# A change to a kernel

A Trainium2 kernel in raw Bass. Each change is traced through the code before it is run; then its result is given, and at the end why.

## The inputs

From the reference program:

~~~python
kernel_name = 'mk_gnn_resnorm_d2_gnn_r64_e0b596'
~~~

The reference program's inputs, by name, type and shape:

~~~text
x: float32 [100000, 32]
src: int32 [25000]
dst: int32 [25000]
edge_attr_16: float32 [25000, 16]
L0_gnn_drone_feat: float32 [64, 16]
L0_gnn_node_W: float32 [64, 32]
L0_gnn_node_b: float32 [64]
L0_gnn_drone_W: float32 [64, 16]
L0_gnn_drone_b: float32 [64]
L0_gnn_convW0: float32 [256, 64]
L0_gnn_att_src0: float32 [4, 64]
L0_gnn_att_dst0: float32 [4, 64]
L0_gnn_convb0: float32 [64]
L0_gnn_ln_g0: float32 [64]
L0_gnn_ln_b0: float32 [64]
L0_gnn_convW1: float32 [256, 64]
L0_gnn_att_src1: float32 [4, 64]
L0_gnn_att_dst1: float32 [4, 64]
L0_gnn_convb1: float32 [64]
L0_gnn_ln_g1: float32 [64]
L0_gnn_ln_b1: float32 [64]
L0_gnn_out_W: float32 [32, 64]
L0_gnn_out_b: float32 [32]
L1_gnn_W_bond: float32 [16, 1024]
L1_gnn_b_bond: float32 [1024]
L1_gnn_W_ih: float32 [96, 32]
L1_gnn_W_hh: float32 [96, 32]
L1_gnn_b_ih: float32 [96]
L1_gnn_b_hh: float32 [96]
~~~

## The kernel

This version passes the check below. Parts that the changes do not touch are left out, as marked.

~~~python
import numpy as np
import concourse.bass as bass
from concourse import mybir
from contextlib import ExitStack
F32 = mybir.dt.float32
I32 = mybir.dt.int32
ALU = mybir.AluOpType
ACT = mybir.ActivationFunctionType
AX = mybir.AxisListType
P = 128
N_NODES, N_EDGES = 100000, 25000
XF, HF, HEADS, BONDF, STEPS = 32, 64, 4, 16, 4
T = -(-N_EDGES // P)
EP = P * T
DB = -(-N_NODES // (16 * P))
NP = DB * 16 * P
NROWS = NP + EP
BT = 28
EB = T // BT
QB = BT // 4
PAY = 2 + BONDF
XROW = 2 * XF + 1
# ... lines 23 to 29 stand in the diff
PARTS = [(0, 512), (512, 384)]
ALL = 16 * T
K_ID, K_C64, K_C32 = (i * P for i in range(3))
K_J64 = 3 * P
K_J2, K_J4 = 4 * P, 4 * P + 2
K_IOTA = 4 * P + 6
K_EDGE = K_IOTA + P
K_JUNK = K_EDGE + T
K_END = K_JUNK + T
W_H0A, W_H0B = 0, P
W_XW = [2 * P, 2 * P + 512]
W_IH = W_XW[1] + 512
W_HH = W_IH + 3 * P
W_COL = W_HH + 3 * P
(C_NODEB, C_DRONEB, C_OUTB, C_BIHR, C_BIHZ, C_BIHN, C_BHHR, C_BHHZ, C_BHHN) = range(9)
C_CONVB, C_G, C_B = [9, 12], [10, 13], [11, 14]
N_COL = 15
W_END = W_COL + N_COL
W_VX, W_VB = W_XW[0], W_XW[0] + 64
# ... lines 49 to 58 left out
D_C0 = 4 * P + 96
D_BC = [D_C0 + 1, D_C0 + 2]
D_OBC, D_EPS, D_BR, D_BZ, D_NBZ = D_C0 + 3, D_C0 + 4, D_C0 + 5, D_C0 + 6, D_C0 + 7
D_J32 = D_C0 + 8
D_XL = [D_J32 + P, D_J32 + P + 48]
D_LC = D_J32 + P + 96
D_END = D_LC + 24
def build(nc, x, src, dst, attr, consts, weights, prep, bondw, sel, out):
    ctx = ExitStack()
    with ctx:
# ... lines 69 to 83 left out
        h0d_dram = dram("h0d_dram", (EB, P, QB * 256), F32)
        h1d_dram = dram("h1d_dram", (EB, P, QB * 256), F32)
        xs_dram = dram("xs_dram", (P, T * XF), F32)
        xt_dram = dram("xt_dram", (EB, P, QB * 256), F32)
# ... lines 88 to 90 left out
        wt = sb("wt", W_END)
        dv = sb("dv", D_END)
        r1 = sb("r1", T * XROW)
        r2 = sb("r2", T * HF)
        r3 = sb("r3", 2 * QB * 512)
# ... lines 96 to 100 left out
        ps = ctx.enter_context(nc.psum_tensor("ps", [P, 8, 512], F32))
        def k(c, n=P):
            return kc[:, c:c + n]
        ident = k(K_ID)
        def col(c):
            return wt[:, W_COL + c:W_COL + c + 1]
        def dcol(c):
            return dv[:, c:c + 1]
# ... lines 109 to 112 left out
        ns_f, nl_f, pm, sm, last, ns_neg, nl_neg, pm_neg, sm_neg = (carve(T) for _ in range(9))
# ... lines 114 to 119 left out
        end_c, carry, lanes = carve(64), carve(64), carve(130)
        phase_ended, phase_begins = sem("phase_ended"), sem("phase_begins")
        ends = {"sp": 0, "pe": 0, "act": 0, "dve": 0}
        def barrier(eng, who, clear=()):
            ends[who] += 1
            eng.drain().then_inc(phase_ended, 1)
            if who == "sp":
                eng.wait_ge(phase_ended, 4 * ends[who])
                for s in clear:
                    eng.sem_clear(s)
                eng.sem_inc(phase_begins, 1)
            else:
                eng.wait_ge(phase_begins, ends[who])
        def phase_sems(phase, names):
            return [nc.alloc_semaphore(name=f"{phase}_{n}") for n in names.split()]
# ... lines 135 to 137 left out
        def loop(eng, n, body):
            with eng.Fori(0, n // 2) as i:
                body(2 * i, i, 0)
                body(2 * i + 1, i, 1)
            body(n - 1, n // 2, 0)
# ... lines 143 to 162 left out
        fl, fl_pe = sem("fl"), sem("fl_pe")
# ... lines 164 to 170 left out
        def prep_sp(sp):
            sp.dma_start(kc[:, 0:K_EDGE], consts[:, 0:K_EDGE]).then_inc(ld, 16)
            sp.dma_start(kc[:, K_EDGE:K_END], consts[:, K_IOTA + 512:K_IOTA + 512 + 2 * T]).then_inc(ld, 16)
            sp.dma_start(wt[:], weights).then_inc(ld, 16)
# ... lines 175 to 183 left out
        def prep_dve_(dve):
# ... lines 185 to 195 left out
            v.tensor_tensor(dcol(D_C0), ps[:, 0, 0:1], col(C_NODEB), ALU.add).then_inc(prep_dve, 1)
# ... lines 197 to 209 left out
            v.tensor_tensor(dcol(D_BZ), col(C_BIHZ), col(C_BHHZ), ALU.add).then_inc(prep_dve, 1)
            dve.wait_ge(prep_dve, 3)
            v.tensor_single_scalar(dcol(D_NBZ), dcol(D_BZ), -1.0, ALU.mult).then_inc(prep_dve, 1)
# ... lines 213 to 215 left out
            v.tensor_copy(wt[:, W_VX:W_VX + HF], ps[:, 6, 0:HF]).then_inc(prep_dve, 1)
            dve.wait_ge(prep_dve, 5)
            v.tensor_tensor(wt[:, W_VX:W_VX + HF], wt[:, W_VX:W_VX + HF], ps[:, 7, 0:HF], ALU.add)
        def prep_pe_(pe):
# ... lines 220 to 255 left out
            mm(ps[:, 5, 96:120], c0, dv[:, D_RD[0]:D_RD[0] + 24], start=False, stop=True).then_inc(prep_pe, 1)
# ... lines 257 to 267 left out
        rows_x = r1[:].rearrange("p (t c) -> p t c", c=XROW)
# ... lines 269 to 280 left out
        def sort_dve(dve):
# ... lines 282 to 295 left out
            def turned(n, sign):
                o = pair[1 - cur[0]].rearrange("p (g c) -> p g c", g=4)
                i = ps[:, 2, :].rearrange("p (g c) -> p g c", g=4)
                dve.wait_ge(s_turned, n + 1)
                if sign is None:
                    m = v.tensor_copy(o, i)
                else:
                    m = v.tensor_tensor(o, i, sign.unsqueeze(1).broadcast_to([P, 4, P]), ALU.mult)
                m.then_inc(s_read, 1)
                dve.wait_ge(s_read, n + 1)
                cur[0] = 1 - cur[0]
# ... lines 307 to 452 left out
        def blk(ap, b):
            return ap[bass.ds(b, 1)].rearrange("o p f -> (o p) f")
# ... lines 455 to 458 left out
        class At:
# ... lines 460 to 464 left out
            def turn(self):
                n = self.round - TURN0 if self.known else -1
                return n if 0 <= n < TURNS else None
            def has(self, d):
                return not self.known or 0 <= self.block(d) < DB
            def half(self, d):
# ... lines 471 to 484 left out
        def after(eng, done, at_, d):
            n = at_.count(d)
            if not at_.known or n > 0:
                eng.wait_ge(done, n)
        def dense_sp(sp):
            def load(at_, d):
                sp.dma_start(xr[at_.ring(d, 2)], blk(x_blk, at_.block(d))).then_inc(n_in[at_.ring(d, 2)], 16)
            def body(at_):
                if at_.has(3):
                    after(sp, n_tr, at_, 1)
                    load(at_, 3)
                if at_.has(-2):
                    after(sp, n_t1e, at_, -2)
                    sp.dma_start(blk(h1_blk, at_.block(-2)), h1o[at_.ring(-2, 2)]).then_inc(n_sh[at_.ring(-2, 2)], 16)
                if at_.has(-4):
                    after(sp, n_t5e, at_, -4)
                    for to in (x1_blk, x1d_blk):
                        sp.dma_start(blk(to, at_.block(-4)), x1o[at_.ring(-4, 2)]).then_inc(n_sx[at_.ring(-4, 2)], 16)
# ... lines 503 to 508 left out
        def dense_pe(pe):
            mm, tr = nc.tensor.matmul, nc.tensor.transpose
            def body(at_):
                def split(first, weight, data, done):
                    for h in range(2):
                        m = mm(ps[:, first + h, :], weight[h] if isinstance(weight, tuple) else weight,
                               data[:, h * 512:(h + 1) * 512] if data.shape[1] > 512 else data, start=True, stop=True)
                    m.then_inc(done, 1)
# ... lines 517 to 531 left out
                if at_.has(-2):
                    after(pe, n_h1, at_, -2)
                    after(pe, n_f3, at_, -3)
                    if at_.turn() is not None:
                        pe.wait_ge(s_read, at_.turn() + 1)
                    split(2, dv[:, D_WC[1]:D_WC[1] + P], h1b[at_.ring(-2, 2)], n_z3)
                if at_.has(-3):
# ... lines 539 to 542 left out
                    mm(ps[:, 6, :], dv[:, D_OB:D_OB + P], h2b[:, 512:1024], start=False, stop=True).then_inc(n_x1, 1)
# ... lines 544 to 549 left out
                if at_.has(-3):
                    after(pe, n_s4, at_, -3)
                    mm(ps[:, 7, :], dv[:, D_J32:D_J32 + P], sq4, start=True, stop=True).then_inc(n_v4, 1)
# ... lines 553 to 556 left out
                if at_.has(1):
                    pe.wait_ge(n_in[at_.ring(1, 2)], 16 * at_.half(1) + 16)
# ... lines 559 to 569 left out
        def dense_act(act):
            a = nc.scalar.activation
            def body(at_):
                def log(out_, in_, ready, at_d, done):
                    after(act, ready, at_, at_d)
                    a(out_, in_, ACT.Ln, bias=dcol(D_EPS)).then_inc(done, 1)
                def power(buf, logged, at_d, done):
                    after(act, logged, at_, at_d)
                    a(buf, buf, ACT.Exp, scale=-0.5).then_inc(done, 1)
                if at_.has(-1):
                    after(act, n_z2, at_, -1)
                    a(wide(sq2), two(0), ACT.Square, bias=dcol(D_BC[0])).then_inc(n_s2, 1)
                if at_.has(0):
                    after(act, n_hm, at_, 0)
                    after(act, n_h1, at_, -2)
                    a(wide(hb[at_.ring(0, 2)]), two(6), ACT.Identity, bias=dcol(D_C0)).then_inc(n_h0, 1)
                if at_.has(-1):
                    after(act, n_h1, at_, -2)
                    log(wide(rs2), two(4), n_v2, -1, n_l2)
                    power(rs2, n_l2, -1, n_r2)
                if at_.has(-2):
                    after(act, n_z3, at_, -2)
                    a(wide(sq3), two(2), ACT.Square, bias=dcol(D_BC[1])).then_inc(n_s3, 1)
                if at_.has(-3):
                    after(act, n_x1, at_, -3)
                    a(sq4, ps[:, 6, :], ACT.Square, bias=dcol(D_OBC)).then_inc(n_s4, 1)
                    after(act, n_t5, at_, -4)
                    log(rs4, ps[:, 7, :], n_v4, -3, n_l4)
                    power(rs4, n_l4, -3, n_r4)
                if at_.has(-2):
                    after(act, n_h2, at_, -3)
                    log(wide(rs3), two(4), n_v3, -2, n_l3)
                if at_.has(1):
                    after(act, n_tr, at_, 1)
                    a(xt_b[at_.ring(1, 4)], ps[:, 7, :], ACT.Identity).then_inc(n_xt, 1)
                if at_.has(-2):
                    power(rs3, n_l3, -2, n_r3)
            nc.scalar.preload_act_table_set("natural_log_exp_and_others")
            dense_rounds(act, body)
        def dense_dve(dve):
            v = nc.vector
            def scaled(at_, d, z, bias, rs, rooted, done):
                after(dve, rooted, at_, d)
                v.scalar_tensor_tensor(out=rs, in0=z, scalar=bias, in1=rs, op0=ALU.add, op1=ALU.mult).then_inc(done, 1)
            def shifted(at_, d, l, tn, scaled_, done):
                after(dve, scaled_, at_, d)
                v.tensor_scalar(tn, tn, col(C_G[l]), col(C_B[l]), ALU.mult, ALU.add).then_inc(done, 1)
            def added(at_, d, tn, h, new, shifted_, done):
                after(dve, shifted_, at_, d)
                v.scalar_tensor_tensor(out=new, in0=tn, scalar=0.0, in1=h, op0=ALU.max, op1=ALU.add).then_inc(done, 1)
# ... lines 620 to 625 left out
            def body(at_):
                decode = at_.known and at_.round >= DECODE
                if at_.has(-4):
                    after(dve, n_t5, at_, -4)
                    if at_.has(-6):
                        dve.wait_ge(n_sx[at_.ring(-4, 2)], 32 * at_.half(-4))
                    v.tensor_copy(x1o[at_.ring(-4, 2)], ps[:, 6, :]).then_inc(n_t5e, 1)
                if decode and stop[0] == "lists":
                    stop[0] = None
                if at_.known:
                    sort_some(20 if at_.turn() is not None else 2)
                if at_.has(-3):
                    scaled(at_, -3, two(2), dcol(D_BC[1]), wide(rs3), n_r3, n_f3)
                    shifted(at_, -3, 1, rs3, n_f3, n_a3)
                if at_.turn() is not None:
                    assert stop[0] == "turn"
                    stop[0] = None
                    sort_some(1)
                if at_.has(-3):
                    after(dve, n_x1, at_, -4)
                    added(at_, -3, rs3, h1b[at_.ring(-3, 2)], h2b, n_a3, n_h2)
                if at_.known:
                    sort_some(6)
                if at_.has(-1):
                    scaled(at_, -1, two(0), dcol(D_BC[0]), wide(rs2), n_r2, n_f2)
                    shifted(at_, -1, 0, rs2, n_f2, n_a2)
                if at_.known:
                    sort_some(2)
                if at_.has(-2):
                    after(dve, n_t1, at_, -2)
                    if at_.has(-4):
                        dve.wait_ge(n_sh[at_.ring(-2, 2)], 16 * at_.half(-2))
                    v.tensor_copy(h1o[at_.ring(-2, 2)].rearrange("p (j h c) -> p h j c", j=4, h=2),
                                  two(4).rearrange("p h (j c) -> p h j c", j=4)).then_inc(n_t1e, 1)
                if at_.has(-1):
                    after(dve, n_h2, at_, -3)
                    added(at_, -1, rs2, hb[at_.ring(-1, 2)], h1b[at_.ring(-1, 2)], n_a2, n_h1)
                if at_.has(-3):
                    scaled(at_, -3, ps[:, 6, :], dcol(D_OBC), rs4, n_r4, n_f4)
                if at_.known:
                    sort_some(5 if at_.turn() is not None and at_.turn() % 2 else 3)
# ... lines 667 to 677 left out
        def flags_dve(dve, order):
            v = nc.vector
            def chain(ins):
                ins.then_inc(fl, 1)
                nfl[0] += 1
                dve.wait_ge(fl, nfl[0])
# ... lines 684 to 694 left out
            if order == 0:
                chain(v.tensor_tensor_scan(sm[:, ::-1], kt[:, ::-1], kt[:, ::-1], 1.0, ALU.mult, ALU.min))
                chain(v.tensor_copy(nl_f, kt))
                chain(v.memset(nl_f[:, T - 1:T], 0.0))
            chain(v.tensor_scalar(kt, kt, -1.0, 1.0, ALU.mult, ALU.add))
            if order == 0:
                chain(v.tensor_copy(last, kt))
                for a, b in ((ns_neg, ns_f), (nl_neg, nl_f), (pm_neg, pm), (sm_neg, sm)):
                    chain(v.tensor_scalar(a, b, 1.0, BIG, ALU.subtract, ALU.mult))
            chain(v.tensor_tensor(kx[:, 1:T + 1], kx[:, 1:T + 1], k(K_JUNK, T), ALU.subtract))
            chain(v.tensor_tensor(kx[:, 1:T + 1], kx[:, 1:T + 1], kt, ALU.mult))
            chain(v.tensor_tensor(put, kx[:, 1:T + 1], k(K_JUNK, T), ALU.add))
            if order == 0:
                chain(v.tensor_single_scalar(border[0], ident, pm[:, T - 1:T], ALU.mult))
                chain(v.tensor_single_scalar(border[1], ident, sm[:, 0:1], ALU.mult))
            else:
                chain(v.tensor_copy(pos_val, k(K_EDGE, T)))
                chain(v.tensor_single_scalar(border[2], ident, pm_s[:, T - 1:T], ALU.mult))
# ... lines 713 to 716 left out
            if order == 0:
                chain(v.tensor_scalar(row_fn[0:64, :], row_f[0:64, :], 1.0, BIG, ALU.subtract, ALU.mult))
                chain(v.tensor_scalar(row_rn[0:64, :], row_r[0:64, :], 1.0, BIG, ALU.subtract, ALU.mult))
# ... lines 720 to 726 left out
        def carry_dve(dve, ends, kk, row, op0, op1, first, reverse=False):
            v = nc.vector
            def chain(ins):
                ins.then_inc(tl_d, 1)
                ntl["d"] += 1
# ... lines 732 to 744 left out
            chain(v.tensor_copy(carry[:, 0:kk], ps[:, 7, 0:kk]))
            dve.wait_ge(tl_d, ntl["d"])
        def carry_pe(pe, kk, reverse=False):
# ... lines 748 to 750 left out
            tr(ps[0:kk, 6, 0:P], end_c[:, 0:kk], ident).then_inc(tl_p, 1)
            ntl["pe_d"] += 1
            pe.wait_ge(tl_d, ntl["pe_d"])
            tr(ps[:, 7, 0:kk], lanes[0:kk, (1 if reverse else 0):(1 if reverse else 0) + P],
               ident[0:kk, 0:kk]).then_inc(tl_p, 1)
            ntl["pe_d"] += 1
        y64_of = [x_[:, 0:T * HF].rearrange("p (f t) -> p f t", t=T) for x_ in (r2, r2)]
        rows64 = r1[:, 0:T * HF].rearrange("p (t f) -> p t f", f=HF)
        xg = r2[:].rearrange("p (d t f) -> p d t f", d=2, f=XF)
        SB = BT * XF
        x1rows = r1[:, 0:T * XF].rearrange("p (t f) -> p t f", f=XF)
        stg = [stage[:, s * BT * HF:(s + 1) * BT * HF] for s in range(2)]
        ht = [r3[:, s * QB * 512:(s + 1) * QB * 512].rearrange("p (q h d c) -> p q h d c", q=QB, h=2, d=2)
              for s in range(2)]
        ht_flat = [r3[:, s * QB * 512:(s + 1) * QB * 512] for s in range(2)]
        xtb = [r2[:, s * QB * 256:(s + 1) * QB * 256] for s in range(2)]
        l12v = l12[:].rearrange("p (j t) -> p j t", j=12)
        alv = alpha[:].rearrange("p (t d h) -> p t d h", d=2, h=HEADS)
        def gat_logits0():
            sems = phase_sems("g0", "in tr xt hm ht lg l12 free st")
            s_in, s_tr, s_xt, s_hm, s_ht, s_lg, s_l12, s_free, s_st = sems
# ... lines 772 to 849 stand in the diff
        def gat_logits1():
            sems = phase_sems("g1", "inh0 inh1 tr ht lg l12")
            s_inh = sems[0:2]
            s_tr, s_ht, s_lg, s_l12 = sems[2:]
            phase_over(sems)
            def past(eng, done, n):
                if n > 0:
                    eng.wait_ge(done, n)
            def sp_(sp):
                for b in range(EB):
                    past(sp, s_lg, QB * (b - 1))
                    sp.dma_start(ht[b % 2][:, :, :, 1, :], h1d_dram[b].rearrange("p (q h c) -> p q h c", q=QB, h=2))\
                        .then_inc(s_inh[b % 2], 16)
            def pe_(pe):
                mm, tr = nc.tensor.matmul, nc.tensor.transpose
                def logits(b, q):
                    pe.wait_ge(s_ht, QB * b + q + 1)
                    past(pe, s_l12, b - 1)
                    for h in range(2):
                        o = ps[:, 4 + b % 2, (2 * q + h) * 24:(2 * q + h) * 24 + 24]
                        mm(o, ht[b % 2][:, q, h, 0, :], dv[:, D_RS[1]:D_RS[1] + 24], start=True, stop=False)
                        m = mm(o, ht[b % 2][:, q, h, 1, :], dv[:, D_RD[1]:D_RD[1] + 24], start=False, stop=True)
                    m.then_inc(s_lg, 1)
                for b in range(EB):
                    pe.wait_ge(h1_in, b + 1)
                    for q in range(QB):
                        past(pe, s_ht, QB * b + q - 1)
                        for h in range(2):
                            first = (b * BT + 4 * q + 2 * h) * HF
                            t = tr(ps[:, q % 2, h * P:(h + 1) * P], r1[:, first:first + P], ident)
                        t.then_inc(s_tr, 1)
# ... lines 881 to 884 left out
                    logits(b, QB - 1)
            def act_(act):
                a = nc.scalar.activation
                for b in range(EB):
                    for q in range(QB):
                        act.wait_ge(s_tr, QB * b + q + 1)
                        past(act, s_lg, QB * (b - 1))
                        a(ht[b % 2][:, q, :, 0, :], ps[:, q % 2, 0:256].rearrange("p (h c) -> p h c", h=2),
                          ACT.Identity).then_inc(s_ht, 1)
                    act.wait_ge(s_lg, QB * b + QB)
                    a(l12v[:, :, b * BT:(b + 1) * BT], ps[:, 4 + b % 2, 0:12 * BT].rearrange("p (t j) -> p j t", j=12),
                      ACT.Identity).then_inc(s_l12, 1)
            return sp_, pe_, act_, sems
        nsx = [0]
        nar = [r2[:, i * HEADS * T:(i + 1) * HEADS * T].rearrange("p (h t) -> p h t", h=HEADS) for i in range(7)]
        def softmax_dve(dve, l):
            v = nc.vector
            def chain(ins):
                ins.then_inc(sx, 1)
                nsx[0] += 1
                dve.wait_ge(sx, nsx[0])
            def scan(o, flag, val, first, op0, op1, rev=False):
                if rev:
                    return v.tensor_tensor_scan(o[:, ::-1], flag[:, ::-1], val[:, ::-1], first, op0, op1)
# ... lines 909 to 967 stand in the diff
            act.wait_ge(sx_act, 3 * l + 1)
            nc.scalar.activation(e, t0, ACT.Exp).then_inc(sx_act, 1)
            nc.scalar.activation(t1, t1, ACT.Exp).then_inc(sx_act, 1)
        def softmax_pe(pe, l):
            if l == 1:
                carry_pe(pe, HEADS, reverse=True)
                carry_pe(pe, HEADS, reverse=True)
            carry_pe(pe, HEADS)
            carry_pe(pe, HEADS, reverse=True)
            carry_pe(pe, HEADS)
            carry_pe(pe, HEADS, reverse=True)
        def gat_values1():
            sems = phase_sems("v1", "in0 in1 near far u tr ut mm y")
            s_in = sems[0:2]
            s_near, s_far, s_u, s_tr, s_ut, s_mm, s_y = sems[2:]
            phase_over(sems)
            G = T // 4
            mix, own, mix_t = ([r3[:, (2 * i + s) * 1024:(2 * i + s + 1) * 1024] for s in range(2)] for i in range(3))
            far_rows = [x_.rearrange("p (t f) -> p t f", f=HF) for x_ in stg]
            def past(eng, done, n):
                if n > 0:
                    eng.wait_ge(done, n)
            def sp_(sp):
                for b in range(EB):
                    past(sp, s_far, QB * (b - 1))
                    sp.dma_start(stg[b % 2], h1r_dram[b]).then_inc(s_in[b % 2], 16)
            def pe_(pe):
                mm, tr = nc.tensor.matmul, nc.tensor.transpose
                def product(g):
                    pe.wait_ge(s_ut, g + 1)
                    past(pe, s_y, g - 1)
                    for t in range(4):
                        for j in range(2):
                            m = mm(ps[:, 4 + g % 2, t * HF:(t + 1) * HF], mix_t[g % 2][:, (2 * t + j) * P:(2 * t + j + 1) * P],
                                   wt[:, W_XW[1] + 2 * j * HF:W_XW[1] + 2 * j * HF + HF], start=j == 0, stop=j == 1)
                    m.then_inc(s_mm, 1)
                for g in range(G):
                    pe.wait_ge(s_u, g + 1)
                    past(pe, s_ut, g - 1)
                    for c in range(8):
                        w = tr(ps[:, 2 * (g % 2) + c // 4, c % 4 * P:(c % 4 + 1) * P], mix[g % 2][:, c * P:(c + 1) * P],
                               ident)
                    w.then_inc(s_tr, 1)
                    if g:
                        product(g - 1)
                product(G - 1)
            def act_(act):
                a = nc.scalar.activation
                def rows(g):
                    act.wait_ge(s_mm, g + 1)
                    a(y64_of[1][:, :, 4 * g:4 * g + 4].rearrange("p f t -> p t f"),
                      ps[:, 4 + g % 2, 0:4 * HF].rearrange("p (t f) -> p t f", f=HF), ACT.Identity).then_inc(s_y, 1)
                for g in range(G):
                    act.wait_ge(s_tr, g + 1)
                    past(act, s_mm, g - 1)
                    a(mix_t[g % 2].rearrange("p (k c) -> p k c", k=2), ps[:, 2 * (g % 2):2 * (g % 2) + 2, :],
                      ACT.Identity).then_inc(s_ut, 1)
# ... lines 1025 to 1027 left out
            def dve_(dve):
                v = nc.vector
                def weighed(g, buf, rows, d, done):
                    v.tensor_tensor(buf[g % 2].rearrange("p (t h f) -> p t h f", h=HEADS, f=HF),
                                    rows.unsqueeze(2).broadcast_to([P, 4, HEADS, HF]),
                                    alv[:, 4 * g:4 * g + 4, d, :].unsqueeze(3).broadcast_to([P, 4, HEADS, HF]),
                                    ALU.mult).then_inc(done, 1)
                def near(g):
                    weighed(g, mix, rows64[:, 4 * g:4 * g + 4, :], 0, s_near)
                def far(g):
                    b, q = g // QB, g % QB
                    if q == 0:
                        dve.wait_ge(s_in[b % 2], 16 * (b // 2) + 16)
# ... lines 1041 to 1054 left out
        def gat_values0():
            sems = phase_sems("v0", "near far u tr ut mm y")
            s_near, s_far, s_u, s_tr, s_ut, s_mm, s_y = sems
            phase_over(sems)
            SPANS = [(t, min(8, T - t)) for t in range(0, T, 8)]
            G = len(SPANS)
            mix, own, mix_t = ([r3[:, (2 * i + s) * 1024:(2 * i + s + 1) * 1024] for s in range(2)] for i in range(3))
            def past(eng, done, n):
                if n > 0:
                    eng.wait_ge(done, n)
            def pe_(pe):
                mm, tr = nc.tensor.matmul, nc.tensor.transpose
                def product(g):
                    t0, n = SPANS[g]
                    pe.wait_ge(s_ut, g + 1)
                    past(pe, s_y, g - 1)
                    for t in range(n):
                        m = mm(ps[:, 4 + g % 2, t * HF:(t + 1) * HF], mix_t[g % 2][:, t * P:(t + 1) * P],
                               wt[:, W_VX:W_VX + HF], start=True, stop=True)
                    m.then_inc(s_mm, 1)
                for g, (t0, n) in enumerate(SPANS):
# ... lines 1076 to 1080 left out
                    w.then_inc(s_tr, 1)
# ... lines 1082 to 1084 left out
            def act_(act):
                a = nc.scalar.activation
                def rows(g):
                    t0, n = SPANS[g]
                    act.wait_ge(s_mm, g + 1)
                    a(y64_of[0][:, :, t0:t0 + n].rearrange("p f t -> p t f"),
                      ps[:, 4 + g % 2, 0:n * HF].rearrange("p (t f) -> p t f", f=HF), ACT.Identity).then_inc(s_y, 1)
                for g, (t0, n) in enumerate(SPANS):
                    act.wait_ge(s_tr, g + 1)
                    past(act, s_mm, g - 1)
                    a(mix_t[g % 2][:, 0:n * P],
                      ps[:, 2 * (g % 2):2 * (g % 2) + 2, :].rearrange("p k c -> p (k c)")[:, 0:n * P],
                      ACT.Identity).then_inc(s_ut, 1)
# ... lines 1098 to 1100 left out
            def dve_(dve):
                v = nc.vector
                def weighed(g, buf, d, done):
                    t0, n = SPANS[g]
                    v.tensor_tensor(buf[g % 2][:, 0:n * P].rearrange("p (t h f) -> p t h f", h=HEADS, f=XF),
                                    rows_x[:, t0:t0 + n, d * XF:(d + 1) * XF].unsqueeze(2).broadcast_to([P, n, HEADS, XF]),
                                    alv[:, t0:t0 + n, d, :].unsqueeze(3).broadcast_to([P, n, HEADS, XF]),
                                    ALU.mult).then_inc(done, 1)
# ... lines 1109 to 1129 left out
        def scan_y(dve, feats, home, steps=steps):
            for i in range(feats // 16):
                part = home[:, i * 16 * T:(i + 1) * 16 * T]
                nc.vector.tensor_tensor_scan(part, steps, part, 0.0, ALU.mult, ALU.add).then_inc(sc, 1)
                nscn[0] += 1
            dve.wait_ge(sc, nscn[0])
        def gat_post(l):
            sems = phase_sems(f"p{l}", "in0 in1 xi0 xi1 so0 so1 tmp row tr ev c sq v ln ex f a h b eb x s4 v4 l4 e4 f4 tx xe")
            s_in, s_xi, s_so = sems[0:2], sems[2:4], sems[4:6]
# ... lines 1139 to 1142 left out
            bias = (wt[:, W_VB:W_VB + 1], dcol(D_BC[1]))[l]
# ... lines 1144 to 1148 left out
            def part(u):
                q0, nq = ((0, 4), (4, 3))[u % 2]
# ... lines 1151 to 1155 left out
            def after(eng, done, n):
                n = min(n, N)
                if n > 0:
                    eng.wait_ge(done, n)
            def sp_(sp):
                def load(u):
                    b, q0, nq, t0 = part(u)
                    after(sp, s_h, u - 1)
                    if l == 0:
                        sp.dma_start(res[u % 2][:, 0:nq * 256], h0d_dram[b][:, q0 * 256:(q0 + nq) * 256])\
                            .then_inc(s_in[u % 2], 16)
                    else:
                        sp.dma_start(res[u % 2][:, 0:nq * 256], h1d_dram[b][:, q0 * 256:(q0 + nq) * 256])\
                            .then_inc(s_in[u % 2], 16)
                        after(sp, s_x, u - 1)
                        sp.dma_start(xin[u % 2][:, 0:nq * P].rearrange("p (q c) -> p q c", q=nq),
                                     xt_dram[b].rearrange("p (q d c) -> p q d c", q=QB, d=2)
                                     [:, q0:q0 + nq, 1, :]).then_inc(s_xi[u % 2], 16)
                load(0)
                load(1)
                for u in range(N):
                    if u + 2 < N:
                        load(u + 2)
                    if l == 0:
                        b, q0, nq, t0 = part(u)
# ... lines 1181 to 1192 left out
            def pe_(pe):
                mm, tr = nc.tensor.matmul, nc.tensor.transpose
                for i in range(N + 3):
                    if i < N:
                        nq = part(i)[2]
# ... lines 1198 to 1205 left out
                        t.then_inc(s_tr, 1)
# ... lines 1207 to 1216 left out
                    if l == 0 and 0 <= i - 2 < N:
                        nq = part(i - 2)[2]
# ... lines 1219 to 1224 left out
                    if l == 1 and 0 <= i - 3 < N:
                        nq = part(i - 3)[2]
# ... lines 1227 to 1232 left out
                    if l == 1 and 0 <= i - 2 < N:
                        nq = part(i - 2)[2]
# ... lines 1235 to 1249 left out
                    if l == 1 and 0 <= i - 2 < N:
# ... lines 1251 to 1253 left out
                        mm(ps[:, 4, 0:m], dv[:, D_J32:D_J32 + P], psq4[:, 0:m], start=True, stop=True).then_inc(s_v4, 1)
            def act_(act):
                a = nc.scalar.activation
                nc.scalar.preload_act_table_set("natural_log_exp_and_others")
                for i in range(N + 4):
                    if i < N:
                        n = part(i)[2] * 256
                        after(act, s_tr, i + 1)
                        a(pst[:, 0:n], flat(6, n), ACT.Identity).then_inc(s_ev, 1)
                    if 0 <= i - 1 < N:
# ... lines 1264 to 1266 left out
                        a(prs[:, 0:n], flat(4, n), ACT.Ln, bias=dcol(D_EPS)).then_inc(s_ln, 1)
                        after(act, s_ln, i)
                        a(prs[:, 0:n], prs[:, 0:n], ACT.Exp, scale=-0.5).then_inc(s_ex, 1)
                    if l == 0 and 0 <= i - 2 < N:
                        b, q0, nq, t0 = part(i - 2)
                        after(act, s_b, i - 1)
                        a(r1[:, t0 * HF:t0 * HF + nq * 256], flat(6, nq * 256), ACT.Identity).then_inc(s_eb, 1)
                        if i % 2:
                            act.wait_ge(s_eb, i - 1)
                            act.sem_inc(rows_ready, 1)
                    if l == 1 and 0 <= i - 3 < N:
                        b, q0, nq, t0 = part(i - 3)
                        after(act, s_tx, i - 2)
                        a(r1[:, t0 * XF:t0 * XF + nq * P], ps[:, 7, 0:nq * P], ACT.Identity).then_inc(s_xe, 1)
                        if i % 2 == 0:
                            act.wait_ge(s_xe, i - 2)
                            act.sem_inc(rows_ready, 1)
                    if l == 1 and 0 <= i - 2 < N:
                        m = part(i - 2)[2] * P
                        after(act, s_x, i - 1)
                        a(psq4[:, 0:m], ps[:, 6, 0:m], ACT.Square, bias=dcol(D_OBC)).then_inc(s_s4, 1)
# ... lines 1288 to 1297 left out
            def dve_(dve):
                v = nc.vector
                def sums(u):
                    b, q0, nq, t0 = part(u)
# ... lines 1302 to 1341 left out
        def gru_blocks(name, first_block, n_dense, n_blocks, regions):
# ... lines 1343 to 1405 left out
            def dgru_pe(pe):
# ... lines 1407 to 1429 left out
                def phase(t, par):
                    n = slots(t)
                    first = isinstance(t, int) and t == 0
                    heads = {2: 0, 4: 1, 6: 2} if slots(t + 1) == 3 else {2: 0} if slots(t + 1) else {}
# ... lines 1434 to 1466 left out
            def dgru_act(act):
# ... lines 1468 to 1484 left out
                def phase(t, par):
                    n = slots(t)
                    first = isinstance(t, int) and t == 0
                    heads = {3: 0, 5: 1, 7: 2} if slots(t + 1) == 3 else {3: 0} if slots(t + 1) else {}
# ... lines 1489 to 1517 left out
            def dgru_dve(dve):
# ... lines 1519 to 1532 left out
                def phase(t, par):
# ... lines 1534 to 1557 left out
                    last = STEPS * n - 1
# ... lines 1559 to 1611 left out
        mg_mm, mg_v, mg_pr, mg_rd, mg_b = (sem(f"mg_{n}") for n in ("mm", "v", "pr", "rd", "b"))
# ... lines 1613 to 1660 left out
        def start_pe(pe):
            tr = nc.tensor.transpose
            def turn(side, b, banks, evicted, n_evicted, done):
                for p, (c, n) in enumerate(PARTS):
                    if n_evicted >= 0:
                        pe.wait_ge(evicted, n_evicted + p + 1)
                    for j in range(n // P):
                        first = side * T * XF + b * SB + c + j * P
                        t = tr(ps[:, banks + p, j * P:(j + 1) * P], r2[:, first:first + P], ident)
                    t.then_inc(done, 1)
# ... lines 1671 to 1723 left out
        def past(eng, done, n):
            if n > 0:
                eng.wait_ge(done, n)
# ... lines 1727 to 1733 left out
            sem(f"s_{n}") for n in ("mr", "mz", "mn", "mi", "r", "z", "n", "t", "u", "d", "e", "h"))
# ... lines 1735 to 1756 left out
        def src_pe(pe, m):
            mm, tr = nc.tensor.matmul, nc.tensor.transpose
            def turn(b):
                pe.wait_ge(r_row, EB * m + b + 1)
                for p, (c, n) in enumerate(PARTS):
                    past(pe, r_at, src_index(m, b, p) - 1)
                    for j in range(n // P):
                        t = tr(ps[:, 4 * p + 3, j * P:(j + 1) * P],
                               row_ring[b % RING][:, c + j * P:c + (j + 1) * P], ident)
                    t.then_inc(r_tr, 1)
# ... lines 1767 to 1785 left out
        def src_act(act, m):
            a = nc.scalar.activation
            def turned(b):
                for p, (c, n) in enumerate(PARTS):
                    act.wait_ge(r_tr, src_index(m, b, p) + 1)
                    a(ag[:, b * SB + c:b * SB + c + n], ps[:, 4 * p + 3, 0:n], ACT.Identity).then_inc(r_at, 1)
# ... lines 1792 to 1868 left out
        def dst_sp(sp, m):
# ... lines 1870 to 1873 left out
            def body(b, slot, ahead=True):
                sp.wait_ge(s["h"], 2 * EB * m + 2 * b + 4)
                sp.dma_start(hd[:, bass.ds(b * SB, SB)], hq[slot]).then_inc(s["st"], 16)
                sp.wait_ge(s["st"], 16 * EB * m + 16 * b + 16)
                sp.sem_inc(s["free"], 1)
                if ahead:
                    load(b + 2, slot)
# ... lines 1881 to 1888 left out
        def dst_msg(eng, gru, msg):
            def body(b, half, slot):
                before = gru(b, half, slot)
                for q in range(QB):
                    if before[q]:
                        before[q]()
                    msg(b - 1, 1 - slot, q)
# ... lines 1896 to 1903 left out
        def dst_pe(pe, m):
            s = ed
            mm, tr = nc.tensor.matmul, nc.tensor.transpose
            def gru(b, half, slot):
                def parts(p):
# ... lines 1909 to 1911 left out
                    def turn():
                        if p == 0:
                            pe.wait_ge(s[f"in{slot}"], 16 * (4 - slot) * m + 16 * half + 16)
                        for j in range(n // P):
                            t = tr(ps[:, 0, j * P:(j + 1) * P], fring[slot][:, c + j * P:c + (j + 1) * P], ident)
                        t.then_inc(s["tr"], 1)
# ... lines 1918 to 1943 left out
        def dst_act(act, m):
            s = ed
            a = nc.scalar.activation
            def gru(b, half, slot):
                def parts(p):
                    c, n = PARTS[p]
                    w = 2 * EB * m + 2 * b + p
                    def turned():
                        act.wait_ge(s["tr"], w + 1)
                        a(e_at[p], ps[:, 0, 0:n], ACT.Identity).then_inc(s["at"], 1)
# ... lines 1954 to 2128 left out
            barrier(sp, "sp", dense_sems)
# ... lines 2130 to 2438 left out
~~~

## The check

Each version is built for the chip and then run in the instruction-level simulator with its race detector on. The run must end, and the outputs must be finite and agree with the reference within bounds. A version can fail by a data race, a semaphore race, a deadlock, NaN or inf, wrong values, a read of memory that it has not written, or a refusal by the build. The simulator fills memory that was never written with NaN and refuses most reads of bytes that still belong to an earlier tile.

## Change 1, to the kernel above

~~~diff
--- before.py
+++ after.py
@@ -23,7 +23,7 @@
 SORT_T, HEAD = 256, 64
 MID, LIFT, IDX_BITS = N_NODES // 2, 256, 15
 FAR = float(np.finfo(np.float32).max)
-GRU0, DSTB = 19, -(-T * XF // 512)
+GRU0, DSTB = 22, -(-T * XF // 512)
 TURN0, TURNS, DECODE, AHEAD = 9, 14, 30, 32
 EPS = 1e-5
 BIG = 1e30
@@ -772,78 +772,87 @@
             phase_over(sems)
             COUPLES = [(0, 2), (2, 2), (4, 2), (6, 1)]
             NC = len(COUPLES)
+            UNITS = NC * EB
+            def past(eng, done, n):
+                if n > 0:
+                    eng.wait_ge(done, n)
+            def unit(w):
+                return w // NC, w // NC % 2, w % 2, *COUPLES[w % NC]
             def sp_(sp):
-                def body(b, half, slot):
-                    sp.wait_ge(s_ht, NC * b + NC + 2)
-                    sp.wait_ge(s_xt, NC * b + NC + 2)
-                    sp.dma_start(blk(h0d_dram, b), ht_flat[slot][:, 0:QB * 256]).then_inc(s_st, 16)
-                    sp.dma_start(blk(xt_dram, b), xtb[slot]).then_inc(s_st, 16)
+                for b in range(EB):
+                    sp.wait_ge(s_ht, NC * b + NC)
+                    sp.wait_ge(s_xt, NC * b + NC)
+                    sp.dma_start(h0d_dram[b], ht_flat[b % 2][:, 0:QB * 256]).then_inc(s_st, 16)
+                    sp.dma_start(xt_dram[b], xtb[b % 2]).then_inc(s_st, 16)
                     sp.wait_ge(s_st, 32 * b + 32)
                     sp.sem_inc(s_free, 1)
-                sp.sem_inc(s_free, 2)
-                loop(sp, EB, body)
             def pe_(pe):
                 mm, tr = nc.tensor.matmul, nc.tensor.transpose
-                def body(b, half, slot):
-                    pe.wait_ge(s_in, b + 1)
-                    for c, (q0, nq) in enumerate(COUPLES):
-                        w, g = NC * b + c, c % 2
-                        pe.wait_ge(s_xt, w + 1)
-                        for q in range(nq):
-                            for d in range(2):
-                                t = tr(ps[:, g, (2 * q + d) * P:(2 * q + d + 1) * P],
-                                       stg[slot][:, d * SB + (q0 + q) * P:d * SB + (q0 + q + 1) * P], ident)
-                        t.then_inc(s_tr, 1)
-                        pe.wait_ge(s_xt, w + 3)
-                        pe.wait_ge(s_ht, w + 1)
-                        rhs = xtb[slot].rearrange("p (q d c) -> p q d c", q=QB, d=2)[:, q0:q0 + nq, 1, :]
-                        for h in range(2):
-                            m = mm(ps[:, 2 + 2 * g + h, 0:nq * P], wt[:, (W_H0A, W_H0B)[h]:(W_H0A, W_H0B)[h] + P],
-                                   rhs, start=True, stop=True)
-                        m.then_inc(s_hm, 1)
-                        if c == 0:
-                            pe.wait_ge(s_l12, b + 1)
-                        for q in range(q0, q0 + nq):
-                            for d in range(2):
-                                m = mm(ps[:, 6 + slot, 48 * q:48 * q + 48],
-                                       xtb[slot][:, q * 256 + d * P:q * 256 + (d + 1) * P],
-                                       dv[:, D_XL[d]:D_XL[d] + 48], start=d == 0, stop=d == 1)
-                    m.then_inc(s_lg, 1)
-                loop(pe, EB, body)
+                def turn(w):
+                    b, slot, g, q0, nq = unit(w)
+                    if w % NC == 0:
+                        pe.wait_ge(s_in, b + 1)
+                    past(pe, s_xt, w - 1)
+                    for q in range(nq):
+                        for d in range(2):
+                            t = tr(ps[:, g, (2 * q + d) * P:(2 * q + d + 1) * P],
+                                   stg[slot][:, d * SB + (q0 + q) * P:d * SB + (q0 + q + 1) * P], ident)
+                    t.then_inc(s_tr, 1)
+                def product(w):
+                    b, slot, g, q0, nq = unit(w)
+                    pe.wait_ge(s_xt, w + 1)
+                    past(pe, s_ht, w - 1)
+                    rhs = xtb[slot].rearrange("p (q d c) -> p q d c", q=QB, d=2)[:, q0:q0 + nq, 1, :]
+                    for h in range(2):
+                        m = mm(ps[:, 2 + 2 * g + h, 0:nq * P], wt[:, (W_H0A, W_H0B)[h]:(W_H0A, W_H0B)[h] + P],
+                               rhs, start=True, stop=True)
+                    m.then_inc(s_hm, 1)
+                    if w % NC == 0:
+                        past(pe, s_l12, b)
+                    for q in range(q0, q0 + nq):
+                        for d in range(2):
+                            m = mm(ps[:, 6 + slot, 48 * q:48 * q + 48],
+                                   xtb[slot][:, q * 256 + d * P:q * 256 + (d + 1) * P],
+                                   dv[:, D_XL[d]:D_XL[d] + 48], start=d == 0, stop=d == 1)
+                    if w % NC == NC - 1:
+                        m.then_inc(s_lg, 1)
+                turn(0)
+                for w in range(UNITS):
+                    if w + 1 < UNITS:
+                        turn(w + 1)
+                    product(w)
             def act_(act):
                 a = nc.scalar.activation
-                def split(b, slot):
+                def split(b):
                     act.wait_ge(x_in, b + 1)
-                    a(stg[slot].rearrange("p (d t f) -> p t d f", d=2, f=XF),
-                      rows_x[:, bass.ds(b * BT, BT), 0:2 * XF].rearrange("p t (d f) -> p t d f", d=2),
+                    a(stg[b % 2].rearrange("p (d t f) -> p t d f", d=2, f=XF),
+                      rows_x[:, b * BT:(b + 1) * BT, 0:2 * XF].rearrange("p t (d f) -> p t d f", d=2),
                       ACT.Identity).then_inc(s_in, 1)
-                def body(b, half, slot, ahead=True):
-                    if ahead:
-                        split(b + 1, 1 - slot)
-                    act.wait_ge(s_free, b + 1)
-                    for c, (q0, nq) in enumerate(COUPLES):
-                        w, g = NC * b + c, c % 2
-                        act.wait_ge(s_tr, w + 1)
-                        a(xtb[slot][:, q0 * 256:(q0 + nq) * 256], ps[:, g, 0:nq * 256], ACT.Identity).then_inc(s_xt, 1)
-                        act.wait_ge(s_hm, w + 1)
-                        a(ht_flat[slot][:, q0 * 256:(q0 + nq) * 256].rearrange("p (q h c) -> p h q c", q=nq, h=2),
-                          ps[:, 2 + 2 * g:4 + 2 * g, 0:nq * P].rearrange("p h (q c) -> p h q c", q=nq),
-                          ACT.Identity, bias=dcol(D_C0)).then_inc(s_ht, 1)
-                act.sem_inc(s_xt, 2)
-                act.sem_inc(s_ht, 2)
-                split(0, 0)
-                with act.Fori(0, EB // 2) as i:
-                    body(2 * i, i, 0)
-                    body(2 * i + 1, i, 1)
-                body(EB - 1, EB // 2, 0, ahead=False)
+                def turned(w):
+                    b, slot, g, q0, nq = unit(w)
+                    if w % NC == 0:
+                        past(act, s_free, b - 1)
+                    act.wait_ge(s_tr, w + 1)
+                    a(xtb[slot][:, q0 * 256:(q0 + nq) * 256], ps[:, g, 0:nq * 256], ACT.Identity).then_inc(s_xt, 1)
+                split(0)
+                turned(0)
+                for w in range(UNITS):
+                    b, slot, g, q0, nq = unit(w)
+                    if w % NC == 0 and b + 1 < EB:
+                        split(b + 1)
+                    if w + 1 < UNITS:
+                        turned(w + 1)
+                    act.wait_ge(s_hm, w + 1)
+                    a(ht_flat[slot][:, q0 * 256:(q0 + nq) * 256].rearrange("p (q h c) -> p h q c", q=nq, h=2),
+                      ps[:, 2 + 2 * g:4 + 2 * g, 0:nq * P].rearrange("p h (q c) -> p h q c", q=nq),
+                      ACT.Identity, bias=dcol(D_C0)).then_inc(s_ht, 1)
             def dve_(dve):
-                def body(b, half, slot):
+                dve.sem_inc(s_l12, 1)
+                for b in range(EB):
                     dve.wait_ge(s_lg, b + 1)
                     nc.vector.tensor_tensor(
-                        l12v[:, :, bass.ds(b * BT, BT)], ps[:, 6 + slot, 0:12 * BT].rearrange("p (t j) -> p j t", j=12),
+                        l12v[:, :, b * BT:(b + 1) * BT], ps[:, 6 + b % 2, 0:12 * BT].rearrange("p (t j) -> p j t", j=12),
                         dv[:, D_LC:D_LC + 12].unsqueeze(2).broadcast_to([P, 12, BT]), ALU.add).then_inc(s_l12, 1)
-                dve.sem_inc(s_l12, 2)
-                loop(dve, EB, body)
                 dve.wait_ge(x_in, EB)
                 nc.vector.tensor_copy(src_d, rows_x[:, :, 2 * XF].bitcast(I32))
             return sp_, pe_, act_, dve_, sems
@@ -909,59 +918,51 @@
                 return v.tensor_tensor_scan(o, flag, val, first, op0, op1)
             def bt(ap):
                 return ap.unsqueeze(1).broadcast_to([P, HEADS, T])
+            def heads(op):
+                for h in range(HEADS):
+                    i = op(h)
+                chain(i)
             a_s, a_d, a_sd = (l12v[:, 4 * i:4 * i + 4, :] for i in range(3))
             e, sf, mf, mr, t0, t1, tot = nar
             if l == 1:
                 for part in (a_d, a_sd):
-                    for h in range(HEADS):
-                        chain(v.tensor_tensor(t0[:, h, :], part[:, h, :], last, ALU.mult))
-                    for h in range(HEADS):
-                        chain(scan(part[:, h, :], nl_f, t0[:, h, :], 0.0, ALU.mult, ALU.add, True))
+                    heads(lambda h: v.tensor_tensor(t0[:, h, :], part[:, h, :], last, ALU.mult))
+                    heads(lambda h: scan(part[:, h, :], nl_f, t0[:, h, :], 0.0, ALU.mult, ALU.add, True))
                     carry_dve(dve, part[:, :, 0], HEADS, row_r, ALU.mult, ALU.add, 0.0, reverse=True)
-                    for h in range(HEADS):
-                        chain(v.scalar_tensor_tensor(out=part[:, h, :], in0=sm, scalar=carry[:, h:h + 1],
-                                                     in1=part[:, h, :], op0=ALU.mult, op1=ALU.add))
-            chain(v.tensor_tensor(e, a_s, a_d, ALU.add))
+                    heads(lambda h: v.scalar_tensor_tensor(out=part[:, h, :], in0=sm, scalar=carry[:, h:h + 1],
+                                                           in1=part[:, h, :], op0=ALU.mult, op1=ALU.add))
+            v.tensor_tensor(e, a_s, a_d, ALU.add)
+            chain(v.scalar_tensor_tensor(out=sf, in0=a_sd, scalar=0.2, in1=a_sd, op0=ALU.mult, op1=ALU.max))
             chain(v.scalar_tensor_tensor(out=e, in0=e, scalar=0.2, in1=e, op0=ALU.mult, op1=ALU.max))
-            chain(v.scalar_tensor_tensor(out=sf, in0=a_sd, scalar=0.2, in1=a_sd, op0=ALU.mult, op1=ALU.max))
             chain(v.tensor_tensor(t0, e, sf, ALU.max))
             for h in range(HEADS):
-                chain(scan(mf[:, h, :], ns_neg, t0[:, h, :], -BIG, ALU.add, ALU.max))
-                chain(scan(mr[:, h, :], nl_neg, t0[:, h, :], -BIG, ALU.add, ALU.max, True))
+                scan(mf[:, h, :], ns_neg, t0[:, h, :], -BIG, ALU.add, ALU.max)
+            heads(lambda h: scan(mr[:, h, :], nl_neg, t0[:, h, :], -BIG, ALU.add, ALU.max, True))
             carry_dve(dve, mf[:, :, T - 1], HEADS, row_fn, ALU.add, ALU.max, -BIG)
-            for h in range(HEADS):
-                chain(v.scalar_tensor_tensor(out=mf[:, h, :], in0=pm_neg, scalar=carry[:, h:h + 1],
-                                             in1=mf[:, h, :], op0=ALU.add, op1=ALU.max))
+            heads(lambda h: v.scalar_tensor_tensor(out=mf[:, h, :], in0=pm_neg, scalar=carry[:, h:h + 1],
+                                                   in1=mf[:, h, :], op0=ALU.add, op1=ALU.max))
             carry_dve(dve, mr[:, :, 0], HEADS, row_rn, ALU.add, ALU.max, -BIG, reverse=True)
-            for h in range(HEADS):
-                chain(v.scalar_tensor_tensor(out=mr[:, h, :], in0=sm_neg, scalar=carry[:, h:h + 1],
-                                             in1=mr[:, h, :], op0=ALU.add, op1=ALU.max))
+            heads(lambda h: v.scalar_tensor_tensor(out=mr[:, h, :], in0=sm_neg, scalar=carry[:, h:h + 1],
+                                                   in1=mr[:, h, :], op0=ALU.add, op1=ALU.max))
             chain(v.tensor_tensor(mf, mf, mr, ALU.max))
-            chain(v.tensor_tensor(t0, e, mf, ALU.subtract))
+            v.tensor_tensor(t0, e, mf, ALU.subtract)
             chain(v.tensor_tensor(t1, sf, mf, ALU.subtract))
             dve.sem_inc(sx_act, 1)
             dve.wait_ge(sx_act, 3 * l + 3)
-            for h in range(HEADS):
-                chain(v.tensor_tensor(sf[:, h, :], t1[:, h, :], last, ALU.mult))
+            heads(lambda h: v.tensor_tensor(sf[:, h, :], t1[:, h, :], last, ALU.mult))
             chain(v.tensor_tensor(t1, e, sf, ALU.add))
-            for h in range(HEADS):
-                chain(scan(mf[:, h, :], ns_f, t1[:, h, :], 0.0, ALU.mult, ALU.add))
+            heads(lambda h: scan(mf[:, h, :], ns_f, t1[:, h, :], 0.0, ALU.mult, ALU.add))
             carry_dve(dve, mf[:, :, T - 1], HEADS, row_f, ALU.mult, ALU.add, 0.0)
-            for h in range(HEADS):
-                chain(v.scalar_tensor_tensor(out=mf[:, h, :], in0=pm, scalar=carry[:, h:h + 1],
-                                             in1=mf[:, h, :], op0=ALU.mult, op1=ALU.add))
-            for h in range(HEADS):
-                chain(v.tensor_tensor(mr[:, h, :], mf[:, h, :], last, ALU.mult))
-            for h in range(HEADS):
-                chain(scan(tot[:, h, :], nl_f, mr[:, h, :], 0.0, ALU.mult, ALU.add, True))
+            heads(lambda h: v.scalar_tensor_tensor(out=mf[:, h, :], in0=pm, scalar=carry[:, h:h + 1],
+                                                   in1=mf[:, h, :], op0=ALU.mult, op1=ALU.add))
+            heads(lambda h: v.tensor_tensor(mr[:, h, :], mf[:, h, :], last, ALU.mult))
+            heads(lambda h: scan(tot[:, h, :], nl_f, mr[:, h, :], 0.0, ALU.mult, ALU.add, True))
             carry_dve(dve, tot[:, :, 0], HEADS, row_r, ALU.mult, ALU.add, 0.0, reverse=True)
-            for h in range(HEADS):
-                chain(v.scalar_tensor_tensor(out=tot[:, h, :], in0=sm, scalar=carry[:, h:h + 1],
-                                             in1=tot[:, h, :], op0=ALU.mult, op1=ALU.add))
-            chain(v.tensor_single_scalar(tot, tot, 1e-16, ALU.add))
+            heads(lambda h: v.scalar_tensor_tensor(out=tot[:, h, :], in0=sm, scalar=carry[:, h:h + 1],
+                                                   in1=tot[:, h, :], op0=ALU.mult, op1=ALU.add))
+            chain(v.tensor_scalar(tot, tot, 1e-16, float(HEADS), ALU.add, ALU.mult))
             chain(v.reciprocal(tot, tot))
-            chain(v.tensor_single_scalar(tot, tot, 1.0 / HEADS, ALU.mult))
-            chain(v.tensor_tensor(alv[:, :, 0].rearrange("p t h -> p h t"), e, tot, ALU.mult))
+            v.tensor_tensor(alv[:, :, 0].rearrange("p t h -> p h t"), e, tot, ALU.mult)
             chain(v.tensor_tensor(alv[:, :, 1].rearrange("p t h -> p h t"), sf, tot, ALU.mult))
         def softmax_act(act, l):
             e, sf, mf, mr, t0, t1, tot = nar
~~~

### Trace

1. The diff in order. (a) `GRU0` goes 19 to 22, `DSTB` is unchanged. (b) In `gat_logits0` the `loop`/`Fori` bodies become static loops, PE and ACT work one unit ahead, and the pre-increments of `s_free`, `s_xt` and `s_ht` go; `s_l12` starts at 1 instead of 2. Touched: `stg`, `xtb` (r2), `ht_flat` (r3), banks 0-7, `l12`, and semaphores in, tr, xt, hm, ht, lg, l12, free and st. (c) In `softmax_dve` four-head groups go through `heads`, which chains only the last instruction; three pairs lose their first chain, two lines swap, and the 1/HEADS factor moves before the reciprocal.

2. Constants: T = 196, EB = 7, QB = 7, NC = 4, UNITS = 28. `unit(w)` gives b = w//4, slot = b%2, g = w%2. Since 4 is even, g equals the old c%2. Unit 0 is (0,0,0,0,2), unit 13 is (3,1,1,2,2), unit 27 is (6,0,1,6,1). Columns reach (6+1)*256 = 1792 = QB*256, and a transpose unit fills at most 512 fp32, one bank. Logits end at 48*6+48 = 336 = 12*BT.

3. Can `turn(w)` overwrite a bank ACT still reads? Bank g was last filled by unit w-2. `past(pe, s_xt, w - 1)` asks for w-1 increments, which are `turned(0..w-2)`. w = 2 waits for 1, w = 27 for 26. Closed by that wait.

4. Product banks 2+2g and 3+2g: `past(pe, s_ht, w - 1)` means the evacuation of w-2 has finished. ACT reads unit w's pair while PE can write only the other pair. The operand is ready by `s_xt >= w + 1`, and ACT waits `s_hm >= w + 1`. No collision here.

5. Logit banks: DVE posts 1 first. At w = 4, b = 1, PE waits for 1, and bank 7 is fresh. At b = 2 it waits for 2, so block 0 has left bank 6. At b = 6 it waits for 6: the initial 1 plus blocks 0..4, and block 4 is the last user of bank 6. Can another increment meet this early? Only DVE posts, the initial one comes before any evacuation, and evacuations follow in order. `s_lg` rises once per block on the last matmul of unit 4b+3. The offset 1 agrees with the new `b`, where the old pair was 2 and `b + 1`.

6. `split(b + 1)` writes `stg[(b+1)%2]`, last read by the transposes of block b-1, ending at unit 4b-1. ACT reaches it at w = 4b, after `turned(4b)` waited `s_tr >= 4b + 1`. The Trainium skill's TensorE page states that matmuls start and complete in program order, so all earlier transposes are over. At w = 0 the other slot is written, which the first unit does not read. The last split is block 6 at w = 20.

7. `turned(4b)` overwrites `xtb[b%2]`, used by block b-2 in PE and in SP's DMA. For PE: it runs in iteration 4b-1, after iteration 4b-2 waited `s_hm >= 4b - 1`. The product of unit 4b-2 was issued after the logit matmuls of unit 4b-5, the last of block b-2, so those reads ended. At b = 2, unit 6's product follows unit 3's logits. For the DMA: `past(act, s_free, b - 1)` needs b-1 increments, blocks 0..b-2. Each comes after `s_st >= 32 * b + 32`, with both DMAs complete and none of the next block in flight, so a partial count cannot stand in. `ht_flat` is guarded by the same wait.

8. SP waits `s_ht` and `s_xt` at 4b+4: for b = 0 that is 4, for b = 6 it is 28, the total. The old +2 offset went with the pre-increments. `h0d_dram[b]` and `xt_dram[b]` are [128, 1792], matching their sources.

9. Is there a cycle? PE in iteration w does `turn(w+1)`, needing turned(w-1), then `product(w)`, needing turned(w) and evacuation w-2. ACT in iteration w does turned(w+1), needing turn(w+1), then evacuates w, needing product(w). At w = 3, `turn(4)` needs `s_in >= 2`, posted by `split(1)` in ACT iteration 0. At w = 7, turned(8) needs `s_free >= 1`: SP block 0, needing `s_ht` 4, already there. At w = 27 no turn follows and product(27) runs. Every wait points backwards.

10. Softmax: is a head read before it is written? In `heads`, the four instructions touch disjoint `[:, h, :]` slices, and none reads another's output. The next group is behind `dve.wait_ge(sx, nsx[0])` on the fourth. The PSUM page calls the VectorE queue strict FIFO, and the VectorE page says the next op does not start until the pipe empties, while warning that a same-engine read-after-write needs a semaphore or an intervening op. Here each dependent group has a wait on the last of its producers or on a later instruction. The lambdas run at once, so late binding of `part` does no harm.

11. The unchained pairs. `e = a_s + a_d` is followed by `sf` from `a_sd`, independent, and then the wait before `e` is read. The forward `mf` scans are followed by four `mr` scans and the wait before `carry_dve` reads `mf`. `t0 = e - mf` and `t1 = sf - mf` write different buffers, and `sem_inc(sx_act, 1)` stands after the wait. The two `alv` writes take indices d = 0 and d = 1 and end on a chained one. `nar` needs 7*784 = 5488 of r2's 12544 elements, with no aliasing. `nsx` counts the actual chains, so fewer increments stay consistent. `sx_act` thresholds are untouched.

12. Values: `(tot + 1e-16) * 4` then reciprocal equals 1/(4(tot+1e-16)), the old product. A zero `tot` gives 2.5e15, finite. The argument order matches other `tensor_scalar` calls.

13. `GRU0`: DB = ceil(100000/2048) = 49. Its use and the regions of `gru_blocks` are left out. Printed code forms phases with `slots(...) == 3`. 19 and 22 both leave remainder 1 modulo 3, and the rest falls from 30 to 27. If phases hold three blocks, both splits keep their remainder. Parity of the phase count and the buffers live beside those blocks cannot be settled from the printed lines, and no fault is shown.

14. The riskiest new access seen is ACT's early write of `xtb[slot]` under PE's logit reads, closed by `act.wait_ge(s_hm, w + 1)` of the prior iteration together with PE order. The unchained DVE groups close through the wait on the last member. What remains is the unprinted use of `GRU0`. The forecast is a pass.

Verdict before the run: it passes the check (chance of passing: 80 in 100).

### Result

The version passed the check. It also gave the right result on a Trainium2 chip.

## Why change 1 passed

A near version failed with a data race:

~~~text
PsumBankConflict: PSUM bank conflict (core 0): PE WRITE(ps) and the earlier DVE READ(ps) both use PSUM bank 7, partitions 0-31, and nothing orders them: the earlier instruction is DVE instruction #797 and engine PE is only synchronized with DVE instructions through #795.
Prior Instruction I-19066 : DVE TensorCopy wait:S[fl]>=19 out=[dt.float32@small_set+4640:[[5448, 64], [1, 128]]] in=[dt.float32@ps_set+3712:[[4096, 64], [1, 128]]]  update:S[fl]++1
[cut]
~~~

From that version to this one:

~~~diff
--- before.py
+++ after.py
@@ -809,5 +809,5 @@
                     m.then_inc(s_hm, 1)
                     if w % NC == 0:
-                        past(pe, s_l12, b - 1)
+                        past(pe, s_l12, b)
                     for q in range(q0, q0 + nq):
                         for d in range(2):
@@ -848,4 +848,5 @@
                       ACT.Identity, bias=dcol(D_C0)).then_inc(s_ht, 1)
             def dve_(dve):
+                dve.sem_inc(s_l12, 1)
                 for b in range(EB):
                     dve.wait_ge(s_lg, b + 1)
~~~

The pass could most easily break at PE's first logit matmul into a bank that an earlier phase used. At unit 4, b = 1 and slot = 1, so PE writes bank 7. `past(pe, s_l12, b)` waits for 1, and `dve.sem_inc(s_l12, 1)` supplies it when DVE enters this phase.

The message names the danger: PE's write against DVE's `TensorCopy` waiting on `fl`. That read starts at 3712, and 3712 - 7*512 = 128, so it is in bank 7. It is likely a copy in the left-out part of `flags_dve`, whose `chain` waits for each instruction, so the later `sem_inc` orders it before PE.

In the near version `past(pe, s_l12, b - 1)` asks for 0 at b = 1, which means no wait, and DVE posts nothing on entry. PE was ordered only through #795, and the read is #797. From b = 2 both versions guard reuse: the new one waits for b, made of the entry post plus blocks 0..b-2.

The deciding rule is the PSUM page's and the message's: two engines may not touch one bank × quadrant unordered. Before the change, two entry posts and a wait for `b + 1` gave the same cover from b = 1 on, and at b = 0 the wait for 1 guarded bank 6 as well. Bank 6 at unit 0 has no `s_l12` wait now. The code of the earlier phases is not all printed, and the clean run reported no conflict there.

The trace in hindsight. The forecast was right. Step 5 decided it: it found the wait for 1 at b = 1 and recounted the offsets for b = 2 and b = 6 correctly. But it gave the wrong picture of the bank. Step 5 is false in "bank 7 is fresh": DVE had read bank 7 from column 128 in instruction #797, and the wait for 1 is what orders that read. The trace therefore counted the entry post as an offset and never named it as the phase's entry guard. Step 13 rested on left-out lines for `GRU0`; the simulator and chip results settle that doubt for this value.

To carry over. When a phase is rewritten with waits skipped for its first trips, check who last read each PSUM bank before the phase, and whether an entry increment still orders that read before the first write.
